# A change to a kernel

A Trainium2 kernel in Tile. Each change is traced through the code before it is run; then its result is given, and at the end why.

## The inputs

From the reference program:

~~~python
kernel_name = 'mk_seq_preln_d1_jaxref_r4_f59a8b'
~~~

The reference program's inputs, by name, type and shape:

~~~text
L0_attn_inputs: float32 [2, 1024, 1024]
L0_attn_conv_w: float32 [3, 1024, 768]
L0_attn_conv_b: float32 [768]
L0_attn_wq: float32 [256, 16, 64]
L0_attn_bq: float32 [16, 64]
L0_attn_wk: float32 [256, 16, 64]
L0_attn_bk: float32 [16, 64]
L0_attn_wv: float32 [256, 16, 64]
L0_attn_bv: float32 [16, 64]
L0_attn_wo: float32 [16, 64, 256]
L0_attn_bo: float32 [256]
L0_attn_proj_w: float32 [256, 1024]
L0_attn_proj_b: float32 [1024]
L0_ffn_W_base: float32 [1024, 1024]
L0_ffn_b_base: float32 [1024]
L0_ffn_lora_A: float32 [16, 8, 1024]
L0_ffn_lora_B: float32 [16, 1024, 8]
L0_ffn_router_W: float32 [16, 1024]
L0_ffn_router_b: float32 [16]
L0_ffn_domain_prior: float32 [16]
L0_ffn_active: int32 [4]
~~~

## The kernel

This version passes the check below. Parts that the changes do not touch are left out, as marked.

~~~python
from contextlib import ExitStack
import concourse.bass as bass
import concourse.tile as tile
from concourse import mybir
from concourse.bass import ds, ts
from concourse.masks import make_identity
from concourse._compat import with_exitstack
F32 = mybir.dt.float32
FR = mybir.dt.float32r
BF = mybir.dt.bfloat16
I32 = mybir.dt.int32
U32 = mybir.dt.uint32
AF = mybir.ActivationFunctionType
ALU = mybir.AluOpType
AX = mybir.AxisListType
PSUM = bass.MemoryType.PSUM
DRAM = bass.MemoryType.DRAM
P = 128
NEG_INF = -1e9
LN_EPS = 1e-5
PRIOR_EPS = 1e-12
LORA_SCALING = 2.0
NV = 6
MV = (1 / 4, -1 / 6, -1 / 6, 1 / 24, 1 / 24, 1.0)
SLOT = {0: 0, 5: 1, 1: 2, 2: 3, 3: 4, 4: 5}
# ... lines 26 to 45 left out
):
    nc = tc.nc
    N, L, D = x.shape
    C = conv_w.shape[2]
    NDC = D // P
    NCC = C // P
    W, HD = wq.shape
    NWC = W // P
    NHP = HD // P
    DH = 64
    O = w_base.shape[1]
    EA = active.shape[1]
    R = 8
    E = lora_b.shape[0] // R
    RA = R + 1
    ZC = EA * RA
    J = L // 4
    JN = N * J
    TC = 512
    JC = TC // 4
    NB = TC // P
    NCHUNK = N * L // TC
    SCALE = 1.0 / 8.0
    xf = x.rearrange("n l d -> (n l) d")
    of = out.rearrange("n l d -> (n l) d")
    const = ctx.enter_context(tc.tile_pool(name="const", bufs=1))
    small = ctx.enter_context(tc.tile_pool(name="small", bufs=4))
    dram = ctx.enter_context(tc.tile_pool(name="dram", bufs=1, space=DRAM))
    identr = const.tile([P, P], FR, name="identr")
    ident = identr.bitcast(F32)
    mhalf = const.tile([P, 1], F32, name="mhalf")
    nc.gpsimd.memset(mhalf, -0.5)
    peps = const.tile([P, 1], F32, name="peps")
    nc.gpsimd.memset(peps, PRIOR_EPS)
    mask = const.tile([P, P], F32, name="mask")
    bia = const.tile([P, 32], F32, name="bia")
    bq8 = const.tile([P, NHP], F32, name="bq8")
    asel = const.tile([P, EA, NDC * RA + 2], F32, name="asel")
    lbias = const.tile([P, EA], F32, name="lbias")
    mdr = [dram.tile([NCHUNK, P, NV, JC], F32, name=f"mdr{c}") for c in range(NCC)]
    ohd = [dram.tile([NWC, P, 2, TC], F32, name=f"ohd{ch}") for ch in range(NCHUNK)]
    bg = ctx.enter_context(tc.tile_pool(name="bg", bufs=1))
    t2p = ctx.enter_context(tc.tile_pool(name="t2p", bufs=6))
    t4p = ctx.enter_context(tc.tile_pool(name="t4p", bufs=12))
    A4 = NHP + 3
    BIG = max(NDC * N * (2 * J + 1), 2 * NWC * 2 * HD, 4 * 2 * (ZC + O))
    def big(name, shape, dt):
        n = 1
        for k in shape:
            n *= k
        return bg.tile([P, BIG], dt, tag="big", name=name)[:, :n]
    def t2(name):
        return t2p.tile([P, TC], F32, tag="t2", name=name)
# ... lines 99 to 101 left out
    def t4(name, shape, dt=FR):
        return t4p.tile([P, *shape], dt, tag="t4", name=name)
    def split(hi, lo, src, on_pool=False):
        nc.scalar.copy(hi, src)
        eng = nc.gpsimd if on_pool else nc.vector
        return eng.tensor_tensor(lo, src, hi, ALU.subtract)
    def split_dve(hi, lo, src):
        nc.scalar.copy(hi, src)
        return nc.vector.tensor_tensor(lo, src, hi, ALU.subtract)
    def rstd_of(var, n):
        ve = small.tile([P, 1], F32, tag="lnve", name=f"lnve_{n}")
        nc.gpsimd.tensor_scalar(ve, var, LN_EPS, None, ALU.add)
        rs = small.tile([P, 1], F32, tag="lnrs", name=f"lnrs_{n}")
        nc.gpsimd.tensor_tensor(rs, ve, mhalf, ALU.pow)
        return rs
    def stats(src, n):
        st = small.tile([P, 2, 6], F32, tag="lnst", name=f"lnst_{n}")
        for h in range(2):
            nc.vector.bn_stats(st[:, h, :], src[:, ts(h, D // 2)])
        mv = small.tile([P, 2], F32, tag="lnmv", name=f"lnmv_{n}")
        nc.vector.bn_aggr(mv, st.rearrange("p a b -> p (a b)"))
        return mv
    def layernorm(dst, src, n):
        mv = stats(src, n)
        rs = rstd_of(mv[:, 1:2], n)
        nc.vector.tensor_scalar(dst, src, mv[:, 0:1], rs, ALU.subtract, ALU.mult)
    def three(ps, l, r, first, last):
        for i, (a, b) in enumerate(((0, 0), (0, 1), (1, 0))):
            nc.tensor.matmul(ps, l[a], r[b], start=first and i == 0, stop=last and i == 2)
    def wrap_index(dst, src, shape, tag):
        ng = small.tile(shape, I32, tag=tag, name=tag)
        nc.vector.tensor_scalar(ng, src, 0, E, ALU.is_lt, ALU.mult)
        nc.vector.tensor_tensor(dst, src, ng, ALU.add)
        nc.vector.tensor_scalar(dst, dst, 0, E - 1, ALU.max, ALU.min)
    ER = EA * R
    ZK = 3 * ER + 2
    bb = const.tile([P, O], FR, name="bb")
    idx_b = const.tile([3 * ER, 1], I32, name="idx_b")
    row = const.tile([P, 1], I32, name="row")
    row_r = const.tile([P, 1], I32, name="row_r")
    def gather_experts():
        act_a = const.tile([P, EA], I32, name="act_a")
        nc.sync.dma_start(act_a, active.to_broadcast([P, EA]))
        act_b = const.tile([3 * ER, 1], I32, name="act_b")
        for i in range(3):
            nc.sync.dma_start(
                act_b[ts(i, ER), :],
                active.rearrange("o e -> e o")[:, :, None].to_broadcast([EA, R, 1]),
            )
        nc.gpsimd.iota(row, pattern=[[0, 1]], base=0, channel_multiplier=1)
        nc.vector.tensor_scalar(row_r, row, R - 1, None, ALU.bitwise_and)
        idx_a = const.tile([P, EA], I32, name="idx_a")
        wrap_index(idx_a, act_a, [P, EA], "nga")
        nc.vector.tensor_scalar(idx_a, idx_a, P, None, ALU.mult)
        nc.vector.tensor_tensor(idx_a, idx_a, row.to_broadcast([P, EA]), ALU.add)
        wrap_index(idx_b, act_b, [3 * ER, 1], "ngb")
        nc.vector.tensor_scalar(idx_b, idx_b, R, None, ALU.mult)
        nc.vector.tensor_tensor(idx_b, idx_b, row_r[: 3 * ER, :], ALU.add)
        for e in range(EA):
            nc.gpsimd.indirect_dma_start(
                out=asel[:, e, :],
                out_offset=None,
                in_=lora_a,
                in_offset=bass.IndirectOffsetOnAxis(ap=idx_a[:, e : e + 1].bitcast(U32), axis=0),
            )
        nc.scalar.activation(lbias, asel[:, :, NDC * RA + 1], AF.Ln, bias=peps)
        nc.vector.tensor_tensor(lbias, lbias, asel[:, :, NDC * RA], ALU.add)
    def load_bb():
        is_lo = const.tile([ZK, 1], F32, name="is_lo")
        nc.vector.memset(is_lo[: 2 * ER], 0.0)
        nc.vector.memset(is_lo[ts(2, ER)], 1.0)
        nc.vector.tensor_scalar(row_r[ds(3 * ER, 2)], row[ds(3 * ER, 2)], 1, None, ALU.bitwise_and)
        nc.vector.tensor_copy(is_lo[ds(3 * ER, 2)], row_r[ds(3 * ER, 2)])
        sign = const.tile([ZK, 1], F32, name="sign")
        nc.vector.tensor_scalar(sign, is_lo, -2.0, 1.0, ALU.mult, ALU.add)
        raw = t4("braw", (O,), F32)[:ZK]
        nc.gpsimd.indirect_dma_start(
            out=raw[: 3 * ER],
            out_offset=None,
            in_=lora_b,
            in_offset=bass.IndirectOffsetOnAxis(ap=idx_b[:, :].bitcast(U32), axis=0),
        )
        nc.sync.dma_start(raw[3 * ER :], b_base.to_broadcast([2, O]))
        hi = t4("bhi", (O,))[:ZK]
        nc.scalar.copy(hi, raw)
        nc.scalar.mul(hi, hi, sign)
        nc.vector.scalar_tensor_tensor(bb[:ZK], raw, is_lo, hi, ALU.mult, ALU.add)
    right = ctx.enter_context(ExitStack())
# ... lines 190 to 192 left out
    home = {3: (xo, 1), 1: (xo, J + 1)}
    ph1 = ctx.enter_context(ExitStack())
    t3p = ph1.enter_context(tc.tile_pool(name="t3p", bufs=23))
    ps_m = ph1.enter_context(tc.tile_pool(name="ps_m", bufs=8, space=PSUM))
    def t3(name, dt=F32):
        return t3p.tile([P, C], dt, tag="t3", name=name)
    def bank(name):
        return ps_m.tile([P, JN], F32, tag="m", name=name)
    xg = x.rearrange("n (b p r) d -> n b r p d", p=P, r=4)
    xts = {}
    xin = right.enter_context(ExitStack())
    xip = xin.enter_context(tc.tile_pool(name="xip", bufs=8, side="right"))
    def load_x(r, n, b):
        if r % 2:
            xt = xip.tile([P, D], F32, tag="xi", name=f"xt_{n}_{b}_{r}")
        else:
            xt = t4(f"xt_{n}_{b}_{r}", (D,), F32)
        nc.sync.dma_start(xt, xg[n, b, r])
        xts[r, n, b] = xt
    tiles = [
        (r, n, b) for rs in ((3, 1), (0, 2)) for n in range(N) for b in range(L // TC) for r in rs
    ]
    moments = {}
    def ln_stats(i):
        k = "%d_%d_%d" % tiles[i]
        xt = xts[tiles[i]]
        mv = stats(xt, k)
        moments[i] = mv[:, 0:1], rstd_of(mv[:, 1:2], k)
    def ln_scale(i):
        k = "%d_%d_%d" % tiles[i]
        xt = xts[tiles[i]]
        mean, rs = moments.pop(i)
        if i % 2 == 0:
            nc.vector.tensor_scalar(xt, xt, mean, rs, ALU.subtract, ALU.mult)
        else:
            nb = small.tile([P, 1], F32, tag="lnnb", name=f"lnnb_{k}")
            nc.gpsimd.tensor_scalar(nb, mean, rs, -1.0, ALU.mult, ALU.mult)
            nc.scalar.activation(xt, xt, AF.Identity, bias=nb, scale=rs)
    def ln_transpose(i):
        r, n, b = tiles[i]
        k = f"{n}_{b}_{r}"
        xt = xts.pop(tiles[i])
        dst, off = home[r]
        for h in range(2):
            pt = bank(f"tr_{k}_{h}").rearrange("p (c j) -> p c j", c=4)
            for c in range(4):
                nc.tensor.transpose(pt[:, c, :], xt[:, ts(4 * h + c, P)], ident)
            nc.scalar.copy(dst[:, ts(h, 4), n, ds(off + b * P, P)], pt)
    raws, us, ukeep, vkeep = {}, {}, {}, {}
    def load_g(v, dc):
        raws[v, dc] = []
        for k in {0: (0,), 5: (2,)}.get(v, (0, 1, 2)):
            g = t3(f"g_{v}_{dc}_{k}")
            nc.sync.dma_start(g, conv_w[k, ts(dc, P), :])
            raws[v, dc].append(g)
    def weights(v, dc):
        if v in (0, 5):
            (u,) = raws.pop((v, dc))
        elif v in (1, 3):
            g0, g1, g2 = raws.pop((v, dc))
            if v == 1:
                nc.vector.tensor_tensor(g0, g0, g2, ALU.add)
                nc.vector.tensor_tensor(g2, g0, g1, ALU.subtract)
                nc.vector.tensor_tensor(g0, g0, g1, ALU.add)
            else:
                nc.vector.scalar_tensor_tensor(g0, g2, 4.0, g0, ALU.mult, ALU.add)
                nc.vector.scalar_tensor_tensor(g2, g1, -2.0, g0, ALU.mult, ALU.add)
                nc.vector.scalar_tensor_tensor(g0, g1, 2.0, g0, ALU.mult, ALU.add)
            u, ukeep[v + 1, dc] = g0, g2
        else:
            u = ukeep.pop((v, dc))
        hl = [t3(f"u{i}_{v}_{dc}", FR) for i in range(2)]
        split_dve(hl[0], hl[1], u)
        us[v, dc] = hl
    def parts(dc, n):
        o, e = (
            t[:, dc, n, :] if isinstance(n, int) else t[:, dc].rearrange("p c n j -> p (c n) j")
            for t in (xo, home[0][0] if 0 in home else xo)
        )
        return (
            o[:, :, 0:J], e[:, :, 0:J], o[:, :, ds(J + 1, J)],
            e[:, :, ds(J + 1, J)], o[:, :, 1 : J + 1], e[:, :, 1 : J + 1],
        )
    units = [(v, n, dc) for v in (0, 5) for n in range(N) for dc in range(0, NDC, 2)]
    vts = {}
    def unit_values(q):
        v, n, dc = units[q]
        i = 0 if v == 0 else 1
        d = parts(ds(dc, 2), n)
        a = t2(f"va_{q}").rearrange("p (c j) -> p c j", c=2)
        nc.vector.scalar_tensor_tensor(a, d[i + 2], -5.0, d[i + 4], ALU.mult, ALU.add)
        nc.vector.scalar_tensor_tensor(a, d[i], 4.0, a, ALU.mult, ALU.add)
        vt = t4(f"v_{q}", (2, 2, J))
        ins = split_dve(vt[:, 0], vt[:, 1], a)
        vts[q] = [[vt[:, i, c, :] for i in range(2)] for c in range(2)]
        return ins
    def values_of(v, dc):
        k = f"{v}_{dc}"
        def tmp(name):
            return t4(f"{name}_{k}", (2 * N, J), F32)
        d = parts(ds(dc, 2), None)
        if v in (1, 3):
            kp = vkeep[v + 1, dc] = tmp("vkeep")
            a, b = tmp("va"), tmp("vb")
            if v == 1:
                nc.vector.scalar_tensor_tensor(a, d[2], -4.0, d[4], ALU.mult, ALU.add)
                nc.vector.scalar_tensor_tensor(b, d[1], -4.0, d[3], ALU.mult, ALU.add)
                nc.vector.tensor_tensor(kp, a, b, ALU.subtract)
                nc.vector.tensor_tensor(a, a, b, ALU.add)
            else:
                nc.vector.tensor_tensor(a, d[4], d[2], ALU.subtract)
                nc.vector.tensor_tensor(b, d[3], d[1], ALU.subtract)
                nc.vector.scalar_tensor_tensor(kp, b, -2.0, a, ALU.mult, ALU.add)
                nc.vector.scalar_tensor_tensor(a, b, 2.0, a, ALU.mult, ALU.add)
        else:
            a = vkeep.pop((v, dc))
        hl = [t4(f"v{i}_{k}", (2 * N, J)) for i in range(2)]
        split_dve(hl[0], hl[1], a)
        return [[h[:, ts(c, N)].rearrange("p n j -> p (n j)") for h in hl] for c in range(2)]
    def evacuate(v, c, pm):
        st = t2(f"m_{v}_{c}")
        if v == 1:
            nc.scalar.activation(st, pm, AF.Identity, bias=bia[:, 24 + c : 25 + c], scale=MV[v])
        else:
            nc.scalar.activation(st, pm, AF.Copy, scale=MV[v])
        nc.scalar.dma_start(
            mdr[c][:, :, SLOT[v], :].rearrange("h p j -> p h j"),
            st.rearrange("p (h j) -> p h j", h=NCHUNK),
        )
        return st
    def mm(pm, v, dc, c, vt, first, last):
        three(pm, [u[:, ts(c, P)] for u in us[v, dc]], vt, first, last)
    order = [(v, dc) for v in (1, 2, 3, 4) for dc in range(0, NDC, 2)]
    made = {}
    def make(i):
        if i < len(order):
            v, dc = order[i]
            weights(v, dc)
            weights(v, dc + 1)
            made[v, dc], made[v, dc + 1] = values_of(v, dc)
    def load_ahead(i):
        if i < len(order) and order[i][0] in (1, 3):
            v, dc = order[i]
            load_g(v, dc)
            load_g(v, dc + 1)
    for t in tiles[:4]:
        load_x(*t)
    nc.gpsimd.dma_start(bia, biases)
    nc.scalar.mul(bq8, bia[:, 0:NHP], SCALE)
    for dc in range(4):
        load_g(0, dc)
    for t in tiles[4:6]:
        load_x(*t)
    for dc in range(4, 6):
        load_g(0, dc)
    for t in tiles[6:8]:
        load_x(*t)
    for dc in range(6, NDC):
        load_g(0, dc)
    with tc.manual_schedule(engines={mybir.EngineType.DVE}):
        ln_stats(0)
        for i in range(4):
            if i < 3:
                ln_stats(i + 1)
            else:
                weights(0, 0)
            ln_scale(i)
            ln_transpose(i)
        first = unit_values(0)
        unit_values(1)
    AHEAD = 2
    def normalize(*which):
        for i in which:
            ln_stats(i)
            ln_scale(i)
            ln_transpose(i)
    def even_tokens():
        xin.close()
        xep = right.enter_context(tc.tile_pool(name="xep", bufs=1, side="right"))
        xe = xep.tile([P, NDC, N, 2 * J + 1], F32, name="xe")
        for n in range(N):
            nc.gpsimd.memset(xe[:, :, n, J : J + 1].rearrange("p c x -> p (c x)"), 0.0)
        home.update({0: (xe, 0), 2: (xe, J + 1)})
    behind = {
        3: lambda: normalize(4, 5, 6, 7),
        7: lambda: (even_tokens(), normalize(8, 9, 10, 11)),
        11: lambda: normalize(12, 13, 14, 15),
    }
    LEAD = 2
    with tc.issue_after(first.ins):
        for q in range(-LEAD, len(units)):
            if 0 <= q + LEAD < len(units):
                v, n, dc = units[q + LEAD]
                if n == 0:
                    for d in (dc, dc + 1):
                        if (v, d) not in us:
                            weights(v, d)
                if q + LEAD > 1:
                    unit_values(q + LEAD)
                behind.get(q + LEAD, int)()
            if 0 <= q < 8:
                load_x(*tiles[8 + q])
            if q < 0:
                continue
            v, n, dc = units[q]
            if (n, dc) == (0, 0):
                pms = [bank(f"pm_{v}_{c}") for c in range(NCC)]
            for i in range(2):
                for c in range(NCC):
                    mm(
                        pms[c][:, ts(n, J)], v, dc + i, c, vts[q][i],
                        dc + i == 0, dc + i == NDC - 1,
                    )
            if 4 <= q < 8:
                load_g(5, dc)
                load_g(5, dc + 1)
            elif 8 <= q < 12 and q % 2:
                load_ahead(q // 2 - 4)
            elif q >= 12 and q % 2:
                load_ahead(q // 2 - 4)
                make(q // 2 - 6)
            if (n, dc) == (1, NDC - 2):
                for c in range(NCC):
                    evacuate(v, c, pms[c])
    for i, (v, dc) in enumerate(order[: 3 * NDC // 2]):
        load_ahead(i + AHEAD + 2)
        make(i + AHEAD)
        if dc == 0:
            pms = [bank(f"pm_{v}_{c}") for c in range(NCC)]
        for d in (dc, dc + 1):
            vt = made.pop((v, d))
            for c in range(NCC):
                mm(pms[c], v, d, c, vt, d == 0, d == NDC - 1)
        if dc == NDC - 2:
            for c in range(NCC):
                evacuate(v, c, pms[c])
    right.close()
    wrp = right.enter_context(tc.tile_pool(name="wrp", bufs=1, side="right", reuse_waits="tile"))
    wqk = big("wqk", (2, 2, NWC, HD), FR).rearrange("p (q h c f) -> p q h c f", q=2, h=2, c=NWC)
    WR = max(2 * NWC * HD, 2 * 2 * (ZC + O))
    def wr(tag, name):
        return wrp.tile([P, WR], FR, tag=tag, name=name)
    wvt = wr("wr0", "wvt")[:, : 2 * NWC * HD].rearrange("p (h c f) -> p h c f", h=2, c=NWC)
    wot = wr("wr1", "wot")[:, : 2 * NHP * W].rearrange("p (h c f) -> p h c f", h=2, c=NHP)
    def load_split(dst, src, n):
        k, f = dst.shape[2:]
        per = max(1, 512 // f)
        for i in range(0, k, per):
            for a in range(0, f, 512):
                w = min(f, 512)
                raw = t3(f"raw_{n}_{i}_{a}")[:, : per * w].rearrange("p (c f) -> p c f", c=per)
                nc.sync.dma_start(
                    raw, src.rearrange("(c p) f -> p c f", p=P)[:, ds(i, per), ds(a, w)]
                )
                split(dst[:, 0, ds(i, per), ds(a, w)], dst[:, 1, ds(i, per), ds(a, w)], raw)
    load_split(wqk[:, 0], wq, "wq")
    load_split(wqk[:, 1], wk, "wk")
    nc.sync.dma_start(mask, causal)
    gather_experts()
    pms = [bank(f"pm_4_{c}") for c in range(NCC)]
    for dc in range(NDC // 2):
        if dc % 2 == 0:
            make(len(order) - NDC // 2 + dc // 2 + AHEAD)
        for c in range(NCC):
            mm(pms[c], 4, dc, c, made[4, dc], dc == 0, False)
    ys, ms = {}, {}
    def tokens(ch, c, pool_tile, last=None):
        k = f"{ch}_{c}"
        if (ch, c) not in ms:
            m = pool_tile(f"ml_{k}").rearrange("p (v j) -> p v j", v=NV)
            nv = NV - 1 if ch == 0 else NV
            nc.sync.dma_start(m[:, :nv], mdr[c][ch, :, :nv])
            ms[ch, c] = m
            if ch == 0:
                return
        m = ms.pop((ch, c))
        pq = t2(f"pq_{k}").rearrange("p (a b j) -> p a b j", a=2, b=2)
        if last is None:
            m1, m2 = m[:, 2:6:2, :], m[:, 3:6:2, :]
            nc.vector.tensor_tensor(pq[:, 0], m1, m2, ALU.add)
            nc.vector.tensor_tensor(pq[:, 1], m1, m2, ALU.subtract)
        else:
            nc.vector.tensor_tensor(pq[:, 0, 0], m[:, 2], m[:, 3], ALU.add)
            nc.vector.tensor_tensor(pq[:, 1, 0], m[:, 2], m[:, 3], ALU.subtract)
            nc.vector.tensor_tensor(pq[:, 0, 1], m[:, 4], last, ALU.add)
            nc.vector.tensor_tensor(pq[:, 1, 1], m[:, 4], last, ALU.subtract)
        y = t2(f"y_{k}").rearrange("p (b r j) -> p b r j", b=NB, r=4)
        def blk(ap):
            return ap.rearrange("p (b j) -> p b j", b=NB)
        p1, p2, q1, q2 = (blk(pq[:, i, j]) for i in range(2) for j in range(2))
        nc.vector.tensor_tensor(y[:, :, 0, :], p1, p2, ALU.add)
        nc.vector.scalar_tensor_tensor(y[:, :, 1, :], q2, 2.0, q1, ALU.mult, ALU.add)
        nc.vector.scalar_tensor_tensor(y[:, :, 2, :], p2, 4.0, p1, ALU.mult, ALU.add)
        nc.vector.scalar_tensor_tensor(y[:, :, 3, :], q2, 8.0, q1, ALU.mult, ALU.add)
        y03 = y[:, :, 0:4:3, :].rearrange("p b r j -> p r b j")
        nc.vector.tensor_tensor(
            y03, y03, m[:, 0:2, :].rearrange("p r (b j) -> p r b j", b=NB), ALU.add
        )
        yt = t4(f"yt_{k}", (2, TC))
        yf = y.rearrange("p b r j -> p (b r j)")
        split(yt[:, 0], yt[:, 1], yf)
        ys[ch, c] = yt
# ... lines 495 to 499 left out
    for c in range(NCC):
        for dc in range(NDC // 2, NDC):
            mm(pms[c], 4, dc, c, made[4, dc], False, dc == NDC - 1)
        st = evacuate(4, c, pms[c])
        tokens(0, c, t3, st[:, :JC])
    ph1.close()
    ap_ = ctx.enter_context(tc.tile_pool(name="att", bufs=2, reuse_waits="tile"))
    ps_b = ctx.enter_context(tc.tile_pool(name="ps_b", bufs=4, space=PSUM, reuse_waits="tile"))
    ps_s = ctx.enter_context(tc.tile_pool(name="ps_s", bufs=4, space=PSUM, reuse_waits="tile"))
    def ml(name):
        return ap_.tile([P, NV * JC], F32, tag="ml", name=name)
    def a4(name, shape, dt=F32):
        return ap_.tile([P, *shape], dt, tag="a4", name=name, bufs=A4)
    vhs, ps, oTs = {}, {}, {}
    def values(ch, g):
        vh = ap_.tile([P, NB, 512], F32, tag="vh", name=f"vh_{ch}_{g}")
        for b in range(NB):
            pv = ps_b.tile([P, 512], F32, tag="mm", name=f"pv_{ch}_{g}_{b}")
            for wc in range(NWC):
                yt = ys[ch, 2 * NWC + wc]
                three(
                    pv,
                    [yt[:, i, ts(b, P)] for i in range(2)],
                    [wvt[:, i, wc, ts(g, 512)] for i in range(2)],
                    wc == 0, wc == NWC - 1,
                )
            if b % 2 == 0:
                nc.vector.tensor_copy(vh[:, b, :], pv)
            else:
                nc.scalar.copy(vh[:, b, :], pv)
        vhs[g] = vh
    def queries_keys(ch, hp):
        res = []
        for q, (b_ap, sc) in enumerate(((bq8, SCALE), (bia[:, NHP : 2 * NHP], 1.0))):
            pq = ps_b.tile([P, TC], F32, tag="mm", name=f"pq_{ch}_{hp}_{q}")
# ... lines 535 to 546 left out
    def scores(ch, hp, qh, kh):
        s = [ps_s.tile([P, NB, P], F32, tag="tr", name=f"s_{ch}_{hp}_{j}") for j in range(2)]
# ... lines 549 to 562 left out
        nmx = small.tile([P, 2 * NB], F32, tag="nmx", name=f"nmx_{ch}_{hp}")
        nc.vector.tensor_reduce(nmx, p, AX.X, ALU.max, negate=True)
        sm = small.tile([P, 2 * NB], F32, tag="sm", name=f"sm_{ch}_{hp}")
# ... lines 566 to 573 left out
        rs = small.tile([P, 2 * NB], F32, tag="rs", name=f"rs_{ch}_{hp}")
# ... lines 575 to 579 left out
    def transpose_p(ch, hp):
        p = ps.pop((ch, hp))
        pT = a4(f"pT_{ch}_{hp}", (2, TC))
        for j in range(2):
            pt = ps_s.tile([P, TC], F32, tag="tr", name=f"pt_{ch}_{hp}_{j}")
# ... lines 585 to 591 left out
    def attend(ch, hp, vh, pT):
        po = ps_b.tile([P, TC], F32, tag="mm", name=f"po_{ch}_{hp}")
# ... lines 594 to 608 left out
    def out_proj(ch, h0, h1):
        for wc in range(NWC):
            if h0 == 0:
                pws[wc] = ps_b.tile([P, TC], F32, tag="mm", name=f"pw_{ch}_{wc}")
# ... lines 613 to 661 left out
    def load_oh(ch):
        for wc in range(NWC):
            oht[ch, wc] = t4(f"oht_{ch}_{wc}", (2, TC))
            nc.sync.dma_start(oht[ch, wc].bitcast(F32), ohd[ch][wc])
    def load_xr(g):
        res[g] = a4(f"xr_{g}", (D,))
        nc.sync.dma_start(res[g], xr_of[g])
    def residual(g):
        ch, b = g // NB, g % NB
        xr = res[g]
        nc.gpsimd.tensor_tensor(xr, xr, pwt["b"], ALU.add)
        for h in range(D // 512):
            pp = ps_s.tile([P, 512], F32, tag="tr", name=f"pp_{g}_{h}")
# ... lines 675 to 685 left out
    def transpose_x(g):
        xn = res[g][1]
        xT = [a4(f"xT{i}_{g}", (NDC, P), FR) for i in range(2)]
        for h in range(2):
            pt = ps_s.tile([P, 4, P], F32, tag="tr", name=f"trx_{g}_{h}")
# ... lines 691 to 696 left out
    def gate(g, pz):
        lg = small.tile([P, EA], F32, tag="lg", name=f"lg_{g}")
        nc.vector.tensor_tensor(lg, pz[:, :, R], lbias, ALU.add)
        nm = small.tile([P, 1], F32, tag="nm", name=f"nm_{g}")
        nc.vector.tensor_reduce(nm, lg, AX.X, ALU.max, negate=True)
        al = small.tile([P, EA], F32, tag="al", name=f"al_{g}")
        asum = small.tile([P, 1], F32, tag="asum", name=f"asum_{g}")
        nc.scalar.activation(al, lg, AF.Exp, bias=nm, accum_out=asum)
        ar = small.tile([P, 1], F32, tag="ar", name=f"ar_{g}")
        nc.vector.reciprocal(ar, asum)
        a2 = small.tile([P, EA], F32, tag="a2", name=f"a2_{g}")
        nc.vector.tensor_scalar(a2, al, ar, LORA_SCALING, ALU.mult, ALU.mult)
        zs = small.tile([P, ER], F32, tag="zs", name=f"zs_{g}")
# ... lines 710 to 715 left out
        zr = small.tile([P, ZK], FR, tag="zr", name=f"zr_{g}")
# ... lines 717 to 721 left out
    def ffn(g, last):
        x2 = res.pop(g)[0]
        xT = xTs.pop(g)
        def add_lora(zT, py, a, b):
            nc.tensor.matmul(
                py, zT, bb[:ZK, a:b], start=False, stop=True, skip_group_check=a == 0
            )
            nc.vector.tensor_tensor(x2[:, a:b], py, x2[:, a:b], ALU.add)
            if last:
                nc.sync.dma_start(or_of[g][:, :, a:b], x2[:, a:b])
        def lora():
            pzt = ps_s.tile([ZK, P], FR, tag="tr", name=f"pzt_{g}")
            nc.tensor.transpose(pzt, zr, identr)
            zT = small.tile([ZK, P], FR, tag="zT", name=f"zT_{g}", bufs=2)
            nc.scalar.copy(zT, pzt)
            return zT
        pys = []
        for k, (a, b) in enumerate(last_cuts if last else cuts):
            py = ps_b.tile([P, b - a], F32, tag="mm", name=f"py_{g}_{k}")
# ... lines 741 to 762 left out
    gs = [ch * NB + b for ch in (2, 3, 0, 1) for b in range(NB)]
    SKEW = 2
    steps = [(ch, hp) for ch in range(NCHUNK) for hp in range(NHP)]
    last = len(steps)
# ... lines 767 to 814 left out
    with tc.manual_schedule(engines={mybir.EngineType.PE}):
        ffn(gs[-1], True)
def kernel(**inputs):
# ... lines 818 to 821 left out
    at = {k[len("L0_attn_"):]: v for k, v in a.items() if k.startswith("L0_attn_")}
# ... lines 823 to 826 left out
    e, r, _ = ff["lora_A"].shape
    o = ff["W_base"].shape[0]
    def column(v):
        return v.reshape(-1, P).T
# ... lines 831 to 840 left out
    causal = np.where(at_row[:, None] >= at_row[None, :], 0.0, NEG_INF).astype(np.float32)
# ... lines 842 to 862 left out
    args = [
        nc.dram_tensor(k, v.shape, mybir.dt.from_np(v.dtype), kind="ExternalInput").ap()
# ... lines 865 to 867 left out
    args.append(nc.dram_tensor("out_0", shape, F32, kind="ExternalOutput").ap())
# ... lines 869 to 873 left out
~~~

## The check

Each version is built for the chip and then run in the instruction-level simulator with its race detector on. The run must end, and the outputs must be finite and agree with the reference within bounds. A version can fail by a data race, a semaphore race, a deadlock, NaN or inf, wrong values, a read of memory that it has not written, or a refusal by the build. The simulator fills memory that was never written with NaN and refuses most reads of bytes that still belong to an earlier tile. Tile gives a tile its slot at its first write; tiles of one tag take their slots in the order in which the code first writes them, while other ready work may be reordered; a deadlock over slots is found when the kernel is built. The race detector takes semaphore waits and drains, with what follows from them, as order. Queue order serves between TensorE's matmuls and transposes, except in the row-tile case below; on another engine it does not order a compute instruction's write after an earlier compute instruction's read, whatever the distance. It also counts as data races, when nothing orders them, two engines on one PSUM bank and 32-partition quadrant, reads included; two matmuls from different row tiles of one tiling mode into one bank and quadrant; and two Pool instructions in which different Q7 cores both read or both write the same 16 partitions, the cores being counted from each operand's start partition. A wait on an engine's compute instruction covers its earlier compute instructions. Most reads of SBUF or PSUM bytes last written under another tensor's name are refused, padding included.

## Change 1, to the kernel above

~~~diff
--- before.py
+++ after.py
@@ -1,4 +1,5 @@
 from contextlib import ExitStack
+from functools import partial
 import concourse.bass as bass
 import concourse.tile as tile
 from concourse import mybir
@@ -82,7 +83,7 @@
     bq8 = const.tile([P, NHP], F32, name="bq8")
     asel = const.tile([P, EA, NDC * RA + 2], F32, name="asel")
     lbias = const.tile([P, EA], F32, name="lbias")
-    mdr = [dram.tile([NCHUNK, P, NV, JC], F32, name=f"mdr{c}") for c in range(NCC)]
+    mdr = [dram.tile([P, NV, NCHUNK, JC], F32, name=f"mdr{c}") for c in range(NCC)]
     ohd = [dram.tile([NWC, P, 2, TC], F32, name=f"ohd{ch}") for ch in range(NCHUNK)]
     bg = ctx.enter_context(tc.tile_pool(name="bg", bufs=1))
     t2p = ctx.enter_context(tc.tile_pool(name="t2p", bufs=6))
@@ -164,6 +165,7 @@
                 in_=lora_a,
                 in_offset=bass.IndirectOffsetOnAxis(ap=idx_a[:, e : e + 1].bitcast(U32), axis=0),
             )
+    def router_bias():
         nc.scalar.activation(lbias, asel[:, :, NDC * RA + 1], AF.Ln, bias=peps)
         nc.vector.tensor_tensor(lbias, lbias, asel[:, :, NDC * RA], ALU.add)
     def load_bb():
@@ -212,58 +214,131 @@
     tiles = [
         (r, n, b) for rs in ((3, 1), (0, 2)) for n in range(N) for b in range(L // TC) for r in rs
     ]
+    plan = []
+    class Op:
+        def __init__(self, engine, takes, due, lead, after, f, lag=0.15):
+            self.engine, self.takes, self.due, self.lead = engine, takes, due, lead
+            self.after, self.f, self.lag = [o for o in after if o is not None], f, lag
+            self.start = self.end = None
+            plan.append(self)
+    def trace():
+        free = dict.fromkeys((o.engine for o in plan), 0.0)
+        todo = {e: [o for o in plan if o.engine == e] for e in free}
+        for ops in todo.values():
+            ops.sort(key=lambda o: o.due)
+        late = 0.0
+        while any(todo.values()):
+            best = None
+            for e, ops in todo.items():
+                held = None
+                for o in ops:
+                    if any(a.end is None for a in o.after):
+                        continue
+                    t = max([free[e], o.due - o.lead + late] + [a.end + a.lag for a in o.after])
+                    if held is None or t < held[0]:
+                        held = (t, o)
+                    if t <= free[e]:
+                        break
+                if held and (best is None or held[0] < best[0]):
+                    best = held
+            t, o = best
+            o.start, o.end = t, t + o.takes
+            free[o.engine] = o.end
+            todo[o.engine].remove(o)
+            if o.engine == "PE":
+                late = max(late, t - o.due)
+        for o in sorted(plan, key=lambda o: o.start):
+            o.f()
+        plan.clear()
     moments = {}
     def ln_stats(i):
         k = "%d_%d_%d" % tiles[i]
-        xt = xts[tiles[i]]
-        mv = stats(xt, k)
-        moments[i] = mv[:, 0:1], rstd_of(mv[:, 1:2], k)
-    def ln_scale(i):
+        mv = stats(xts[tiles[i]], k)
+        rs = rstd_of(mv[:, 1:2], k)
+        if HOW[i] == "both":
+            nb = small.tile([P, 1], F32, tag="lnnb", name=f"lnnb_{k}")
+            nc.gpsimd.tensor_scalar(nb, mv[:, 0:1], rs, -1.0, ALU.mult, ALU.mult)
+            moments[i] = nb, rs
+        else:
+            moments[i] = mv[:, 0:1], rs
+    def ln_sum(i):
         k = "%d_%d_%d" % tiles[i]
         xt = xts[tiles[i]]
-        mean, rs = moments.pop(i)
-        if i % 2 == 0:
-            nc.vector.tensor_scalar(xt, xt, mean, rs, ALU.subtract, ALU.mult)
+        sm = small.tile([P, 1], F32, tag="lnsm", name=f"lnsm_{k}")
+        nc.scalar.activation(xt, xt, AF.Identity, accum_out=sm)
+        nm = small.tile([P, 1], F32, tag="lnnm", name=f"lnnm_{k}")
+        nc.gpsimd.tensor_scalar(nm, sm, -1.0 / D, None, ALU.mult)
+        moments[i] = nm
+    def ln_square(i):
+        k = "%d_%d_%d" % tiles[i]
+        nm = moments[i]
+        sq = small.tile([P, 1], F32, tag="lnsq", name=f"lnsq_{k}")
+        junk = t2p.tile([P, D], BF, tag="t2", name=f"junk_{k}")
+        nc.scalar.activation(junk, xts[tiles[i]], AF.Square, bias=nm, accum_out=sq)
+        ve = small.tile([P, 1], F32, tag="lnvr", name=f"lnvr_{k}")
+        nc.gpsimd.tensor_scalar(ve, sq, 1.0 / D, None, ALU.mult)
+        rs = rstd_of(ve, k)
+        nb = small.tile([P, 1], F32, tag="lnnb", name=f"lnnb_{k}")
+        nc.gpsimd.tensor_tensor(nb, nm, rs, ALU.mult)
+        moments[i] = nb, rs
+    def ln_scale(i):
+        xt = xts[tiles[i]]
+        m, rs = moments.pop(i)
+        if HOW[i] == "vector":
+            nc.vector.tensor_scalar(xt, xt, m, rs, ALU.subtract, ALU.mult)
         else:
-            nb = small.tile([P, 1], F32, tag="lnnb", name=f"lnnb_{k}")
-            nc.gpsimd.tensor_scalar(nb, mean, rs, -1.0, ALU.mult, ALU.mult)
-            nc.scalar.activation(xt, xt, AF.Identity, bias=nb, scale=rs)
-    def ln_transpose(i):
+            nc.scalar.activation(xt, xt, AF.Identity, bias=m, scale=rs)
+    trs = {}
+    def transpose(i, h):
         r, n, b = tiles[i]
-        k = f"{n}_{b}_{r}"
-        xt = xts.pop(tiles[i])
+        pt = bank(f"tr_{n}_{b}_{r}_{h}").rearrange("p (c j) -> p c j", c=4)
+        for c in range(4):
+            nc.tensor.transpose(pt[:, c, :], xts[tiles[i]][:, ts(4 * h + c, P)], ident)
+        trs[i, h] = pt
+    def transposed(i, h):
+        r, n, b = tiles[i]
         dst, off = home[r]
-        for h in range(2):
-            pt = bank(f"tr_{k}_{h}").rearrange("p (c j) -> p c j", c=4)
-            for c in range(4):
-                nc.tensor.transpose(pt[:, c, :], xt[:, ts(4 * h + c, P)], ident)
-            nc.scalar.copy(dst[:, ts(h, 4), n, ds(off + b * P, P)], pt)
-    raws, us, ukeep, vkeep = {}, {}, {}, {}
+        nc.scalar.copy(dst[:, ts(h, 4), n, ds(off + b * P, P)], trs.pop((i, h)))
+        if h == 1:
+            xts.pop(tiles[i])
+    def even_tokens():
+        xin.close()
+        xep = right.enter_context(tc.tile_pool(name="xep", bufs=1, side="right"))
+        xe = xep.tile([P, NDC, N, 2 * J + 1], F32, name="xe")
+        for n in range(N):
+            nc.gpsimd.memset(xe[:, :, n, J : J + 1].rearrange("p c x -> p (c x)"), 0.0)
+        home.update({0: (xe, 0), 2: (xe, J + 1)})
+    raws, us, ukeep, vkeep, vts, pms = {}, {}, {}, {}, {}, {}
+    def tap(k, dc):
+        return conv_w[k, ts(dc, P), :]
     def load_g(v, dc):
-        raws[v, dc] = []
-        for k in {0: (0,), 5: (2,)}.get(v, (0, 1, 2)):
-            g = t3(f"g_{v}_{dc}_{k}")
-            nc.sync.dma_start(g, conv_w[k, ts(dc, P), :])
-            raws[v, dc].append(g)
-    def weights(v, dc):
         if v in (0, 5):
-            (u,) = raws.pop((v, dc))
-        elif v in (1, 3):
-            g0, g1, g2 = raws.pop((v, dc))
-            if v == 1:
-                nc.vector.tensor_tensor(g0, g0, g2, ALU.add)
-                nc.vector.tensor_tensor(g2, g0, g1, ALU.subtract)
-                nc.vector.tensor_tensor(g0, g0, g1, ALU.add)
-            else:
-                nc.vector.scalar_tensor_tensor(g0, g2, 4.0, g0, ALU.mult, ALU.add)
-                nc.vector.scalar_tensor_tensor(g2, g1, -2.0, g0, ALU.mult, ALU.add)
-                nc.vector.scalar_tensor_tensor(g0, g1, 2.0, g0, ALU.mult, ALU.add)
-            u, ukeep[v + 1, dc] = g0, g2
+            raws[v, dc] = t3(f"g_{v}_{dc}")
+            nc.sync.dma_start(raws[v, dc], tap(0 if v == 0 else 2, dc))
         else:
-            u = ukeep.pop((v, dc))
-        hl = [t3(f"u{i}_{v}_{dc}", FR) for i in range(2)]
-        split_dve(hl[0], hl[1], u)
-        us[v, dc] = hl
+            raws[v, dc] = [t3(f"g{k}_{v}_{dc}") for k in range(2)]
+            nc.sync.dma_start(raws[v, dc][0], tap(0 if v == 1 else 2, dc))
+            nc.sync.dma_start(raws[v, dc][1], tap(1, dc))
+    def scale_g(v, dc):
+        nc.scalar.mul(raws[v, dc][0], raws[v, dc][0], 4.0)
+    def sum_g(v, dc, k):
+        nc.gpsimd.dma_start(raws[v, dc][0], tap(k, dc), accum_op=ALU.add)
+    def combine(v, dc):
+        s, g1 = raws.pop((v, dc))
+        if v == 1:
+            u, w = s, g1
+            nc.vector.scalar_tensor_tensor(w, g1, -2.0, s, ALU.mult, ALU.add)
+        else:
+            u, w = t3(f"u_{v}_{dc}"), g1
+            nc.vector.scalar_tensor_tensor(u, g1, 2.0, s, ALU.mult, ALU.add)
+            nc.vector.scalar_tensor_tensor(w, g1, -2.0, s, ALU.mult, ALU.add)
+        raws[v, dc], raws[v + 1, dc] = u, w
+    def u_hi(v, dc):
+        us[v, dc] = [t3(f"u{i}_{v}_{dc}", FR) for i in range(2)]
+        nc.scalar.copy(us[v, dc][0], raws[v, dc])
+    def u_lo(v, dc):
+        hi, lo = us[v, dc]
+        nc.vector.tensor_tensor(lo, raws.pop((v, dc)), hi, ALU.subtract)
     def parts(dc, n):
         o, e = (
             t[:, dc, n, :] if isinstance(n, int) else t[:, dc].rearrange("p c n j -> p (c n) j")
@@ -274,158 +349,209 @@
             e[:, :, ds(J + 1, J)], o[:, :, 1 : J + 1], e[:, :, 1 : J + 1],
         )
     units = [(v, n, dc) for v in (0, 5) for n in range(N) for dc in range(0, NDC, 2)]
-    vts = {}
-    def unit_values(q):
+    def unit_sum(q):
         v, n, dc = units[q]
+        d = parts(ds(dc, 2), n)
         i = 0 if v == 0 else 1
-        d = parts(ds(dc, 2), n)
         a = t2(f"va_{q}").rearrange("p (c j) -> p c j", c=2)
         nc.vector.scalar_tensor_tensor(a, d[i + 2], -5.0, d[i + 4], ALU.mult, ALU.add)
         nc.vector.scalar_tensor_tensor(a, d[i], 4.0, a, ALU.mult, ALU.add)
+        vts[q] = a
+    def unit_hi(q):
         vt = t4(f"v_{q}", (2, 2, J))
-        ins = split_dve(vt[:, 0], vt[:, 1], a)
+        nc.scalar.copy(vt[:, 0], vts[q])
+        vts[q] = vts[q], vt
+    def unit_lo(q):
+        a, vt = vts[q]
+        nc.vector.tensor_tensor(vt[:, 1], a, vt[:, 0], ALU.subtract)
         vts[q] = [[vt[:, i, c, :] for i in range(2)] for c in range(2)]
-        return ins
-    def values_of(v, dc):
-        k = f"{v}_{dc}"
-        def tmp(name):
-            return t4(f"{name}_{k}", (2 * N, J), F32)
+    def tokens_sum(v, dc):
         d = parts(ds(dc, 2), None)
-        if v in (1, 3):
-            kp = vkeep[v + 1, dc] = tmp("vkeep")
-            a, b = tmp("va"), tmp("vb")
-            if v == 1:
-                nc.vector.scalar_tensor_tensor(a, d[2], -4.0, d[4], ALU.mult, ALU.add)
-                nc.vector.scalar_tensor_tensor(b, d[1], -4.0, d[3], ALU.mult, ALU.add)
-                nc.vector.tensor_tensor(kp, a, b, ALU.subtract)
-                nc.vector.tensor_tensor(a, a, b, ALU.add)
-            else:
-                nc.vector.tensor_tensor(a, d[4], d[2], ALU.subtract)
-                nc.vector.tensor_tensor(b, d[3], d[1], ALU.subtract)
-                nc.vector.scalar_tensor_tensor(kp, b, -2.0, a, ALU.mult, ALU.add)
-                nc.vector.scalar_tensor_tensor(a, b, 2.0, a, ALU.mult, ALU.add)
+        a, b, kp = (t4(f"{n}_{v}_{dc}", (2 * N, J), F32) for n in ("va", "vb", "vkeep"))
+        if v == 1:
+            nc.vector.scalar_tensor_tensor(a, d[2], -4.0, d[4], ALU.mult, ALU.add)
+            nc.vector.scalar_tensor_tensor(b, d[1], -4.0, d[3], ALU.mult, ALU.add)
+            nc.vector.tensor_tensor(kp, a, b, ALU.subtract)
+            nc.vector.tensor_tensor(a, a, b, ALU.add)
         else:
-            a = vkeep.pop((v, dc))
-        hl = [t4(f"v{i}_{k}", (2 * N, J)) for i in range(2)]
-        split_dve(hl[0], hl[1], a)
-        return [[h[:, ts(c, N)].rearrange("p n j -> p (n j)") for h in hl] for c in range(2)]
-    def evacuate(v, c, pm):
+            nc.vector.tensor_tensor(a, d[4], d[2], ALU.subtract)
+            nc.vector.tensor_tensor(b, d[3], d[1], ALU.subtract)
+            nc.vector.scalar_tensor_tensor(kp, b, -2.0, a, ALU.mult, ALU.add)
+            nc.vector.scalar_tensor_tensor(a, b, 2.0, a, ALU.mult, ALU.add)
+        vkeep[v, dc], vkeep[v + 1, dc] = a, kp
+    def v_hi(v, dc):
+        hl = vts[v, dc] = [t4(f"v{i}_{v}_{dc}", (2 * N, J)) for i in range(2)]
+        nc.scalar.copy(hl[0], vkeep[v, dc])
+    def v_lo(v, dc):
+        hl = vts[v, dc]
+        nc.vector.tensor_tensor(hl[1], vkeep.pop((v, dc)), hl[0], ALU.subtract)
+    def evacuate(v, c):
         st = t2(f"m_{v}_{c}")
         if v == 1:
-            nc.scalar.activation(st, pm, AF.Identity, bias=bia[:, 24 + c : 25 + c], scale=MV[v])
+            nc.scalar.activation(
+                st, pms[c], AF.Identity, bias=bia[:, 24 + c : 25 + c], scale=MV[v]
+            )
         else:
-            nc.scalar.activation(st, pm, AF.Copy, scale=MV[v])
+            nc.scalar.activation(st, pms[c], AF.Copy, scale=MV[v])
         nc.scalar.dma_start(
-            mdr[c][:, :, SLOT[v], :].rearrange("h p j -> p h j"),
-            st.rearrange("p (h j) -> p h j", h=NCHUNK),
+            mdr[c][:, SLOT[v]], st.rearrange("p (h j) -> p h j", h=NCHUNK)
         )
         return st
     def mm(pm, v, dc, c, vt, first, last):
         three(pm, [u[:, ts(c, P)] for u in us[v, dc]], vt, first, last)
-    order = [(v, dc) for v in (1, 2, 3, 4) for dc in range(0, NDC, 2)]
-    made = {}
-    def make(i):
-        if i < len(order):
-            v, dc = order[i]
-            weights(v, dc)
-            weights(v, dc + 1)
-            made[v, dc], made[v, dc + 1] = values_of(v, dc)
-    def load_ahead(i):
-        if i < len(order) and order[i][0] in (1, 3):
-            v, dc = order[i]
-            load_g(v, dc)
-            load_g(v, dc + 1)
-    for t in tiles[:4]:
-        load_x(*t)
-    nc.gpsimd.dma_start(bia, biases)
-    nc.scalar.mul(bq8, bia[:, 0:NHP], SCALE)
-    for dc in range(4):
-        load_g(0, dc)
-    for t in tiles[4:6]:
-        load_x(*t)
-    for dc in range(4, 6):
-        load_g(0, dc)
-    for t in tiles[6:8]:
-        load_x(*t)
-    for dc in range(6, NDC):
-        load_g(0, dc)
-    with tc.manual_schedule(engines={mybir.EngineType.DVE}):
-        ln_stats(0)
-        for i in range(4):
-            if i < 3:
-                ln_stats(i + 1)
+    def new_banks(v):
+        for c in range(NCC):
+            pms[c] = bank(f"pm_{v}_{c}")
+    def multiply_unit(q, i):
+        v, n, dc = units[q]
+        for c in range(NCC):
+            if (n, dc, i) == (0, 0, 0):
+                pms[c] = bank(f"pm_{v}_{c}")
+            mm(
+                pms[c][:, ts(n, J)], v, dc + i, c, vts[q][i],
+                dc + i == 0, dc + i == NDC - 1,
+            )
+    def multiply(v, dc, c):
+        if dc == 0:
+            pms[c] = bank(f"pm_{v}_{c}")
+        h = ts(dc % 2, N)
+        vt = [t[:, h].rearrange("p n j -> p (n j)") for t in vts[v, dc - dc % 2]]
+        mm(pms[c], v, dc, c, vt, dc == 0, dc == NDC - 1)
+    HALF, TR = 2.15, 0.45
+    DVE, ACT, PE, DMA = "DVE", "ACT", "PE", "DMA"
+    def load(due, lead, f, *args, takes=1.1, after=()):
+        return Op(DMA, takes, due, lead, after, lambda: f(*args), lag=2.0)
+    loaded, gs, gone = {}, {}, {}
+    for k, i in enumerate([0, 1, 2, 3, "g", "g", "g", "g", 4, 5, "g", "g", 6, 7, "g", "g"]
+                          + list(range(8, 16))):
+        if i == "g":
+            gs[0, len(gs)] = load(-50.0 + k, 50.0, load_g, 0, len(gs))
+        else:
+            loaded[i] = load(-50.0 + k, 50.0, load_x, *tiles[i], takes=1.4)
+    at = [14.0]
+    banks = []
+    seen = {}
+    def turn(i, h):
+        due = at[0]
+        if h == 0:
+            how = HOW[i]
+            if how == "scalar":
+                o = Op(ACT, 1.1, due - 8.0, 8.0, [loaded[i]], partial(ln_sum, i), lag=0.5)
+                o = Op(ACT, 1.1, due - 5.5, 8.0, [o], partial(ln_square, i), lag=1.3)
             else:
-                weights(0, 0)
-            ln_scale(i)
-            ln_transpose(i)
-        first = unit_values(0)
-        unit_values(1)
-    AHEAD = 2
-    def normalize(*which):
-        for i in which:
-            ln_stats(i)
-            ln_scale(i)
-            ln_transpose(i)
-    def even_tokens():
-        xin.close()
-        xep = right.enter_context(tc.tile_pool(name="xep", bufs=1, side="right"))
-        xe = xep.tile([P, NDC, N, 2 * J + 1], F32, name="xe")
-        for n in range(N):
-            nc.gpsimd.memset(xe[:, :, n, J : J + 1].rearrange("p c x -> p (c x)"), 0.0)
-        home.update({0: (xe, 0), 2: (xe, J + 1)})
-    behind = {
-        3: lambda: normalize(4, 5, 6, 7),
-        7: lambda: (even_tokens(), normalize(8, 9, 10, 11)),
-        11: lambda: normalize(12, 13, 14, 15),
+                o = Op(DVE, 1.45, due - 5.5, 8.0, [loaded[i]], partial(ln_stats, i), lag=1.2)
+            e, us = (DVE, 0.75) if how == "vector" else (ACT, 1.15)
+            seen[i] = Op(e, us, due - 2.2, 8.0, [o], partial(ln_scale, i))
+        o = Op(
+            PE, TR, due, 6.0, [seen[i], banks[-2] if len(banks) > 7 else None],
+            partial(transpose, i, h),
+        )
+        if (i, h) == (8, 0):
+            gone["even"] = Op(
+                DMA, 0.01, due - 2.0, 50.0, [seen["tr", j, 1] for j in range(8)], even_tokens
+            )
+        after = [o] + ([gone["even"]] if i > 7 else [])
+        seen["tr", i, h] = o
+        banks.append(Op(ACT, 0.52, due + TR, 8.0, after, partial(transposed, i, h)))
+        at[0] += TR
+        seen[i, h] = banks[-1]
+    def weights_due(v, d, due, after):
+        o = Op(ACT, 0.76, due - 5.0, 12.0, [after], partial(u_hi, v, d))
+        return Op(DVE, 0.89, due - 2.5, 12.0, [o, after], partial(u_lo, v, d))
+    HOW = ["vector", "both"] + ["vector", "both"] + ["both"] * 12
+    for i in (6, 9):
+        HOW[i] = "scalar"
+    between = {
+        (0, 0): [(0, 1), (1, 1)], (0, 1): [(2, 1), (3, 1)],
+        (1, 1): [(4, 0), (5, 0)], (2, 0): [(6, 0), (7, 0)],
+        (2, 1): [(4, 1), (5, 1)], (3, 0): [(6, 1), (7, 1)],
+        (5, 1): [(8, 0), (9, 0)], (6, 0): [(10, 0), (11, 0)],
+        (6, 1): [(8, 1), (9, 1)], (7, 0): [(10, 1), (11, 1)],
+        (9, 1): [(12, 0), (13, 0)], (10, 0): [(14, 0), (15, 0)],
+        (10, 1): [(12, 1), (13, 1)], (11, 0): [(14, 1), (15, 1)],
     }
-    LEAD = 2
-    with tc.issue_after(first.ins):
-        for q in range(-LEAD, len(units)):
-            if 0 <= q + LEAD < len(units):
-                v, n, dc = units[q + LEAD]
-                if n == 0:
-                    for d in (dc, dc + 1):
-                        if (v, d) not in us:
-                            weights(v, d)
-                if q + LEAD > 1:
-                    unit_values(q + LEAD)
-                behind.get(q + LEAD, int)()
-            if 0 <= q < 8:
-                load_x(*tiles[8 + q])
-            if q < 0:
-                continue
-            v, n, dc = units[q]
-            if (n, dc) == (0, 0):
-                pms = [bank(f"pm_{v}_{c}") for c in range(NCC)]
-            for i in range(2):
-                for c in range(NCC):
-                    mm(
-                        pms[c][:, ts(n, J)], v, dc + i, c, vts[q][i],
-                        dc + i == 0, dc + i == NDC - 1,
-                    )
-            if 4 <= q < 8:
-                load_g(5, dc)
-                load_g(5, dc + 1)
-            elif 8 <= q < 12 and q % 2:
-                load_ahead(q // 2 - 4)
-            elif q >= 12 and q % 2:
-                load_ahead(q // 2 - 4)
-                make(q // 2 - 6)
-            if (n, dc) == (1, NDC - 2):
-                for c in range(NCC):
-                    evacuate(v, c, pms[c])
-    for i, (v, dc) in enumerate(order[: 3 * NDC // 2]):
-        load_ahead(i + AHEAD + 2)
-        make(i + AHEAD)
-        if dc == 0:
-            pms = [bank(f"pm_{v}_{c}") for c in range(NCC)]
+    idle = []
+    def keep_busy(n):
+        if not idle:
+            idle.append(bank("idle"))
+        for _ in range(n):
+            nc.tensor.transpose(idle[0][:, :P], ident, ident)
+    WARM = 64
+    Op(PE, 7.0, -50.0, 50.0, [], lambda: keep_busy(WARM))
+    for i in range(4):
+        turn(i, 0)
+    last, ready = None, {}
+    for q, (v, n, dc) in enumerate(units):
+        base = 0 if v == 0 else 8
+        took = [seen.get((base + 4 * n + i, dc // 4)) for i in range(4)]
+        if None in took:
+            for i in range(4):
+                turn(base + 4 * n + i, dc // 4)
+            took = [seen[base + 4 * n + i, dc // 4] for i in range(4)]
+        due = at[0]
+        o = Op(DVE, 1.28, due - 5.5, 9.0, took, partial(unit_sum, q))
+        o = Op(ACT, 0.55, due - 3.5, 9.0, [o], partial(unit_hi, q))
+        side = Op(DVE, 0.64, due - 1.5, 9.0, [o], partial(unit_lo, q))
+        for i in range(2):
+            d = dc + i
+            if n == 0:
+                if v == 5:
+                    gs[5, d] = load(at[0] - 12.0, 12.0, load_g, 5, d)
+                ready[v, d] = weights_due(v, d, at[0], gs[v, d])
+            after = [last, side, ready[v, d]]
+            if v == 5 and n == 0 and d == 0:
+                after += [gone[0, 1]]
+            last = Op(PE, HALF, at[0], 6.0, after, partial(multiply_unit, q, i), lag=0.0)
+            at[0] += HALF
+            for j in between.get((q, i), []):
+                turn(*j)
+        if (n, dc) == (1, NDC - 2):
+            for c in range(NCC):
+                gone[v, c] = Op(ACT, 0.62, at[0] + 0.1 * c, 3.0, [last], partial(evacuate, v, c))
+    steps = [(v, dc) for v in (1, 2, 3) for dc in range(0, NDC, 2)] + [(4, 0), (4, 2)]
+    for v, dc in steps:
+        due = at[0]
+        if (v, dc) == (2, 0):
+            Op(DMA, 0.1, due, 3.0, [last], lambda: nc.sync.dma_start(mask, causal))
+            Op(DVE, 1.0, due, 3.0, [last], gather_experts)
+        if (v, dc) == (3, 0):
+            Op(ACT, 0.3, due, 3.0, [last], router_bias)
+        if v in (1, 3):
+            kept = Op(DVE, 4.7, due - 9.0, 22.0, banks, partial(tokens_sum, v, dc))
+            gone["t", v, dc] = gone["t", v + 1, dc] = kept
+        o = Op(ACT, 1.1, due - 5.0, 14.0, [gone["t", v, dc]], partial(v_hi, v, dc))
+        side = Op(DVE, 1.18, due - 3.0, 14.0, [o], partial(v_lo, v, dc))
         for d in (dc, dc + 1):
-            vt = made.pop((v, d))
+            due = at[0]
+            if v in (1, 3):
+                if v == 1:
+                    o = load(due - 34.0, 6.0, load_g, v, d, takes=2.2)
+                    for k in (1, 2):
+                        o = load(due - 35.0 + 7.0 * k, 0.0, sum_g, v, d, k, takes=2.2, after=[o])
+                    o = Op(DVE, 0.9, due - 9.5, 9.0, [o], partial(combine, v, d))
+                else:
+                    o = load(due - 28.0, 6.0, load_g, v, d, takes=2.2)
+                    o = Op(ACT, 0.76, due - 21.0, 0.0, [o], partial(scale_g, v, d))
+                    o = load(due - 21.0, 0.0, sum_g, v, d, 0, takes=2.2, after=[o])
+                    o = Op(DVE, 1.8, due - 9.5, 9.0, [o], partial(combine, v, d))
+                gone["g", v, d] = gone["g", v + 1, d] = o
+            ready[v, d] = weights_due(v, d, due, gone["g", v, d])
             for c in range(NCC):
-                mm(pms[c], v, d, c, vt, d == 0, d == NDC - 1)
+                after = [last, side, ready[v, d]]
+                if d == 0:
+                    after.append(gone.get((v - 1 if v > 1 else 5, c + 4 - 6 if c > 1 else 0)))
+                last = Op(PE, HALF / 3, at[0], 6.0, after, partial(multiply, v, d, c), lag=0.0)
+                at[0] += HALF / 3
         if dc == NDC - 2:
             for c in range(NCC):
-                evacuate(v, c, pms[c])
+                gone[v, c] = Op(ACT, 0.62, at[0] + 0.1 * c, 3.0, [last], partial(evacuate, v, c))
+    engines = mybir.EngineType
+    with tc.manual_schedule(
+        engines={engines.DVE, engines.Activation, engines.PE, engines.SP, engines.Pool}
+    ):
+        nc.gpsimd.dma_start(bia, biases)
+        Op(ACT, 0.2, 40.0, 3.0, [], lambda: nc.scalar.mul(bq8, bia[:, 0:NHP], SCALE))
+        trace()
     right.close()
     wrp = right.enter_context(tc.tile_pool(name="wrp", bufs=1, side="right", reuse_waits="tile"))
     wqk = big("wqk", (2, 2, NWC, HD), FR).rearrange("p (q h c f) -> p q h c f", q=2, h=2, c=NWC)
@@ -447,21 +573,19 @@
                 split(dst[:, 0, ds(i, per), ds(a, w)], dst[:, 1, ds(i, per), ds(a, w)], raw)
     load_split(wqk[:, 0], wq, "wq")
     load_split(wqk[:, 1], wk, "wk")
-    nc.sync.dma_start(mask, causal)
-    gather_experts()
-    pms = [bank(f"pm_4_{c}") for c in range(NCC)]
-    for dc in range(NDC // 2):
-        if dc % 2 == 0:
-            make(len(order) - NDC // 2 + dc // 2 + AHEAD)
-        for c in range(NCC):
-            mm(pms[c], 4, dc, c, made[4, dc], dc == 0, False)
+    for v, dc in ((4, 4), (4, 6)):
+        v_hi(v, dc)
+        v_lo(v, dc)
+        for d in (dc, dc + 1):
+            u_hi(v, d)
+            u_lo(v, d)
     ys, ms = {}, {}
     def tokens(ch, c, pool_tile, last=None):
         k = f"{ch}_{c}"
         if (ch, c) not in ms:
             m = pool_tile(f"ml_{k}").rearrange("p (v j) -> p v j", v=NV)
             nv = NV - 1 if ch == 0 else NV
-            nc.sync.dma_start(m[:, :nv], mdr[c][ch, :, :nv])
+            nc.sync.dma_start(m[:, :nv], mdr[c][:, :nv, ch, :])
             ms[ch, c] = m
             if ch == 0:
                 return
@@ -499,8 +623,8 @@
     load_bb()
     for c in range(NCC):
         for dc in range(NDC // 2, NDC):
-            mm(pms[c], 4, dc, c, made[4, dc], False, dc == NDC - 1)
-        st = evacuate(4, c, pms[c])
+            multiply(4, dc, c)
+        st = evacuate(4, c)
         tokens(0, c, t3, st[:, :JC])
     ph1.close()
     ap_ = ctx.enter_context(tc.tile_pool(name="att", bufs=2, reuse_waits="tile"))
~~~

### Trace

1. Hunks in order.
- `partial` import.
- `mdr` becomes `[P, NV, NCHUNK, JC]`, with matching writes and reads.
- `router_bias` is split from `gather_experts`.
- `Op`/`trace` plan start times on a model, sort, and call each closure.
- LN is split into stats, sum/square, scale, `transpose` and `transposed`; new tags lnsm, lnnm, lnsq, lnvr; `junk` in t2.
- `load_g`, `sum_g` (accumulating Pool DMA), `scale_g`, `combine`, `u_hi`/`u_lo` on t3.
- Unit and token values are split, on t2/t4.
- `pms` becomes a dict, read and rewritten inside closures; `evacuate(v, c)`.
- `turn`, the `idle` bank, and dues and leads.
- The tail for (4,4) and (4,6) goes through `multiply`.

2. Sizes. `xo`'s halves and `bank` of `[P, JN]` in one 2 KiB bank give J=256, N=2, L=1024, NCHUNK=4, JC=128. D=1024 gives NDC=8. `HALF` is 18 matmuls of 256 columns (about 1.9 us at 2.4 GHz), and `c + 4 - 6 if c > 1` fits c up to 5, so NCC=6. `ps_m` has 8 slots.

3. Is `mdr` consistent? The write `mdr[c][:, SLOT[v]]` is [P,4,128] and `st` is "p (h j)" with h=4. The read `mdr[c][:, :nv, ch, :]` is [P,nv,128]. Slot 5 (v=4) is skipped for chunk 0 and supplied as `last`. It matches.

4. Is the filter arithmetic kept? v=1: tap0 plus tap1 plus tap2 by `sum_g` k=1,2, then w = s - 2·g1 = g0-g1+g2. v=3: 4·tap2 + tap0, then plus and minus 2·tap1. Same values as before. Accumulate is SWDGE only by the Trainium skill's page DMA: Bandwidth & Descriptors, and it is issued on gpsimd. It reads its destination, so it must wait for the earlier DMA; both touch the same tile, a dependency that Tile tracks. Closed.

5. LN forms: "both" gives nb = -mean·rs with rs; "scalar" gives nm = -sum/D, var = sq/D, nb = nm·rs. `us` inside `turn` is local and hides nothing that `turn` needs. Closed.

6. `idle`: 64 transposes of `ident` into one bank, nothing read back; the slot frees after its last transpose. Its op has due -50 and starts at 0, so `late = max(late, t - o.due)` becomes 50. Every later op is then held to due - lead + 50. For PE that is due+44, for evacuations due+47. Loads of x start from 0 to about 30 and are traced before the LN compute.

7. t4 under the early loads: tiles 8..15 have even r, so eight of the twelve slots are taken; four serve the v_q tiles. `unit_hi` runs from due-12.5+50 against PE at due+44, about 1.5 units ahead. Four are enough. In the v=1 stage the count near `v_hi(1,4)` is at least 4 vkeep + 2 va + 6 halves = 12. It is tight.

8. t3 (23): the eight `us[5,*]` pairs hold 16; loads of v=1 add 2 each. The fourth must wait for `us[5,0]`, freed by q=12 on PE. What q=12 needs is traced earlier, so no cycle shows.

9. `pms` is looked up when a closure runs, not when its `Op` is made. Can `multiply_unit` for v=5 replace `pms[c]` before `evacuate(0, c)` has read it? At q=8, i=0 the closure executes `pms[c] = bank(f"pm_{v}_{c}")` for all six c, since (n, dc, i) is (0,0,0). Its only evacuation dependency is `after += [gone[0, 1]]`.

10. Run the model there. Let T be the start of evacuate(0,0): the later of last.end and due+47, ACT being free. Each takes 0.62 on ACT: c=0 at T, c=1 at T+0.62, ending at T+1.24, c=2 at T+1.24, c=3 at T+1.86, c=4 at T+2.48, c=5 at T+3.10. The multiply may start at 1.24 + lag 0.15, so T+1.39. Any ACT op between the evacuations only makes c=3 later.

11. Might another dependency hold the multiply past T+3.1? With A the due of q=8: `unit_sum(8)` may start at A+35.5, `unit_hi` at A+37.5, `unit_lo` at A+39.5. Weights (5,0) load from A+26, with `u_hi` from A+33 and `u_lo` from A+35.5. T is at least A+47. Its inputs, tiles 8..11 half 0, were turned after (5,1) and (6,0). DVE work up to here is about 42 us and ACT about 39 us, against some 45 us of PE dues plus the leads. No printed dependency supplies the missing delay; PE's next transposes, (12,0) on, are due over 8 us later with lead 6. So the multiply starts at about T+1.39.

12. `for o in sorted(plan, key=lambda o: o.start): o.f()` therefore calls evacuate(0,0..2), then `multiply_unit(8, 0)`, then evacuate(0,3..5). By then `pms[3]` is pm_5_3. `evacuate` runs `nc.scalar.activation(st, pms[c], AF.Copy, ...)` over all 512 columns, but pm_5_3 has been written only through `pms[c][:, ts(n, J)]` with n=0, columns 0..255. Columns 256..511 belong to whatever tile last held the slot. pm_0_3's sums are never read under the name pm_0_3.

13. Does this become a slot deadlock first? pm_5_0..pm_5_5 need six slots: two free, three from pm_0_0..2 after their evacuations, and one from pm_0_3, which now has no reader and is released after its matmuls. Transpose banks were released by `transposed`. PE goes on. Tile orders the read after the traced writers, so it is not a race either.

14. The later stages use `multiply(v, dc, c)`, replacing one `pms[c]` at a time: replacement c comes at about 0.77+0.72c after evacuation 0 starts, evacuation c at 0.62c. Those stay ordered on modelled times, so the fault is confined to v=0 to v=5.

15. Left-out lines (`residual`, `ffn` and others) do not touch this point.

16. Forecast: the first fault met should be evacuate(0,3) reading the half of pm_5_3 that nothing has written under that name; the simulator refuses it. Wrong slot-0 sums would follow if that read were allowed. The residual doubt is in the hand-run model times, since a multiply delayed by 1.7 us or more would restore the order, and in the tight t4/t3 counts, which could give a build deadlock instead.

Verdict before the run: it reads memory that it has not written, or goes out of bounds (chance of passing: 14 in 100).

### Result

The version read memory that it had not written, or went out of bounds.

~~~text
RuntimeError: Attempt to read data for psum tensor pm_5_3_1004 (id: 35) accessed memory that's potentially conflicting with
  - pm_0_3_367 (line 202, id: 11)
~~~

## Trying a fix

Steps 9 to 12 found it: the refused read is of `pm_5_3_1004` (id 35), whose unwritten half still belongs to `pm_0_3_367` (line 202, id 11). The first multiply must follow all six evacuations; `multiply`'s printed offset `c + 4 - 6` leaves the same gap.

~~~diff
--- before.py
+++ after.py
@@ -501,5 +501,5 @@
             after = [last, side, ready[v, d]]
             if v == 5 and n == 0 and d == 0:
-                after += [gone[0, 1]]
+                after += [gone[0, c] for c in range(NCC)]
             last = Op(PE, HALF, at[0], 6.0, after, partial(multiply_unit, q, i), lag=0.0)
             at[0] += HALF
@@ -540,5 +540,5 @@
                 after = [last, side, ready[v, d]]
                 if d == 0:
-                    after.append(gone.get((v - 1 if v > 1 else 5, c + 4 - 6 if c > 1 else 0)))
+                    after.append(gone[v - 1 if v > 1 else 5, c])
                 last = Op(PE, HALF / 3, at[0], 6.0, after, partial(multiply, v, d, c), lag=0.0)
                 at[0] += HALF / 3
~~~

Each name in `pms` is now replaced only after the evacuation that looks it up has been traced, in all stages. Every key of `gone` used exists by then. The first multiply of v=5 moves by about 2.5 us in the model, so `late` grows and later closures can change places. The tight t4 and t3 counts, or a fault hidden behind the refused read, are the remaining risk. Chance of passing: 70 in 100.

The patched version passed the check.

The run confirms that the build and the simulator accept both lines; the patched version was not run on a chip. The patch cures the fault. The plan gives up starting the first v=5 multiply before evacuations 3 to 5. The change to `multiply` was not tested alone, so it is not proven that it was needed. "must follow all six evacuations" holds only while one closure rebinds all six entries of a shared `pms`; an `evacuate` that keeps its own binding would remove the wrong lookup too.

## Why change 1 failed

The deciding rule is the check's: most reads of SBUF or PSUM bytes last written under another tensor's name are refused, `evacuate`'s among them.

In the kernel before the change, program order protected these lines: the `evacuate` calls came before `pms` was rebound.

A chip would be harmed (not run). By the code, v=5 partial sums scaled by `MV[0]` would enter slot 0, and the v=0 sums that they overwrote (columns 0 to 255 of that bank) would never be evacuated.

The trace in hindsight. Steps 9, 10 and 12 decided the case, and they hold. The leads of step 11 hold when recounted. The result settles step 16's doubts: no t3, t4 or bank deadlock stopped the build, and no delay restored the order before evacuation 3. Step 14 rested on modelled times with no other ACT work between the evacuations; the failing run does not reach that stage, and the patched version orders it by a dependency instead. Step 7's v=1 slot count was also only an estimate; the patched version passed with its own order, which does not prove the count.

To carry over. Where traced calls become closures sorted by a modelled start time, check each shared dictionary entry: every closure that reads the old binding must be ordered, by a dependency and not by luck of times, before the one that rebinds it, or the key must tell the bindings apart.
